# Quantized cross-attention followed by a top-2 LoRA mixture feed-forward block

A Trainium2 kernel in raw Bass, and a series of changes to it. Each change is traced through the code, then its result is given.

A preparation stage projects queries, keys and values in 50 steps over three-deep rings, quantizes them and stores them to DRAM tensors. The attention stage runs 16 heads of 4 query blocks and 3 key bodies each: PE writes score tiles into a ring of three PSUM banks, ACT writes their exponentials into the ring `y`, Pool rounds those into `xh`, and PE accumulates both in `ACC`. Between score tiles PE runs 26 jobs per body in `s1_buf` (PSUM banks 0 to 3) for the next head's row maxima, and DVE reduces them. The last stage projects the attention output, adds the residual, routes each token to two of eight experts and runs the feed-forward layers, with its weights loaded by SP during the last head. Every engine runs its own program, and counted semaphores alone order them.

## The inputs

The reference program's inputs, by name, type and shape:

~~~text
x: float32 [16, 100, 256]
ctx_2048: float32 [16, 1444, 256]
L0_xattn_Wq: float32 [256, 256]
L0_xattn_bq: float32 [256]
L0_xattn_Wkv: float32 [256, 512]
L0_xattn_bkv: float32 [512]
L0_xattn_Wp: float32 [256, 256]
L0_xattn_bp: float32 [256]
L0_ffn_Wr: float32 [256, 8]
L0_ffn_br: float32 [8]
L0_ffn_W1: float32 [256, 1024]
L0_ffn_b1: float32 [1024]
L0_ffn_W2: float32 [1024, 256]
L0_ffn_b2: float32 [256]
L0_ffn_A1: float32 [8, 16, 256]
L0_ffn_B1: float32 [8, 1024, 16]
L0_ffn_A2: float32 [8, 16, 1024]
L0_ffn_B2: float32 [8, 256, 16]
~~~

## The kernel

This version passes the check below. Parts that the changes do not touch are left out, as marked.

~~~python
from contextlib import ExitStack
import concourse.bass as bass
import numpy as np
from concourse import mybir
F32 = mybir.dt.float32
BF16 = mybir.dt.bfloat16
F16 = mybir.dt.float16
ALU = mybir.AluOpType
ACT = mybir.ActivationFunctionType
AX = mybir.AxisListType
RMAX = bass.bass_isa.ReduceOp.max
ds = bass.ds
P = 128
BATCH, SEQ, D = 16, 100, 256
H, HD = 16, 16
NQ = BATCH * SEQ
NK = 16 * 1444
E, R, FF = 8, 16, 1024
DC = D // P
FC = FF // P
LORA_SCALE = 2.0
EPS = 1e-5
QMAX = 127.0
PMAX = 255.0
SMIN = 1e-8
RNE = 12582912.0
INT_STEP = 2.0 ** -24
QT_TILES = 13
NQP = QT_TILES * P
XTILES = 16
TPS = 4
STEP = TPS * P
Q_STEPS = XTILES // TPS
K_STEPS = NK // STEP
STEPS = Q_STEPS + K_STEPS + 1
RING = 3
LOOP_AT = Q_STEPS + 1
LOOP_N = (STEPS - 1 - RING - LOOP_AT) // RING
BODIES = 12
CHUNKS = 2 * BODIES
CSTEP = 962
CSIZE = NK - (CHUNKS - 1) * CSTEP
CHALF = CSIZE // 2
JOBS = 2 * QT_TILES
BLOCKS, BODY_C = 4, 3
QB = NQ // BLOCKS
GROUPS, GT = 15, 4
BTILES = GROUPS * GT
TILES = BODY_C * BTILES + 1
LASTK = NK - P
DUP = BODY_C * BTILES * P - LASTK
YR = 5
LAG_SUM, LAG_PV = 1, 2
S2_RING = 3
SINGLE = (2, 6, 10, 14)
JOBS_AT = [1 if s in SINGLE else 2 for s in range(GROUPS)]
REGION = BTILES * P
REGIONS = [(0, REGION), (REGION, REGION), (2 * REGION, NK - 2 * REGION)]
KROWS = ((0, 0), (16, 0), (32, 0), (48, 1), (64, 1), (80, 2))
QROWS = ((0, 0), (16, 1), (32, 2), (48, 0), (64, 1), (80, 0))
NROW = 6 * HD
MROW = NROW + 3
SROWS = (0, 16, 32, 64, 80, 96)
HALVES = ((0, 48), (64, 112))
QS_PARTS = ((0, 7), (7, QT_TILES))
VCH = 20
VPARTS = GROUPS // 5
SLOTS_BLOCK = BODY_C * JOBS + 2
SLOTS_HEAD = BLOCKS * SLOTS_BLOCK + 2
assert sum(JOBS_AT) == JOBS and CSIZE % 2 == 0 and DUP == 64
assert Q_STEPS + 1 + RING * LOOP_N <= STEPS - 2
EPI_SLOT = 6
ITEMS = FC * E
BATCH_I = 8
AR, CR = 4, 16
R_STEPS = 8 + 2 * 9 + 1
class Step:
    def __init__(self, first, i=None):
        self.first, self.i = first, i
        self.n = first if i is None else first + RING * i
        self.r = first % RING
    def uses(self, since):
        u = (self.first - since) // RING + 1
        return u if self.i is None else u + self.i
    def __add__(self, k):
        return Step(self.first + k, self.i)
def prep_slots(eng, slot):
    for k in range(-1, LOOP_AT):
        slot(Step(k))
    with eng.Fori(0, LOOP_N) as i:
        for s in range(RING):
            slot(Step(LOOP_AT + s, i))
    for k in range(LOOP_AT + RING * LOOP_N, STEPS + 1):
        slot(Step(k))
def has(k, first=0):
    return k.i is not None or first <= k.first < STEPS
def build(nc, x, ctx, Wq, bq, Wkv, bkv, Wp, bp, Wr, br, W1, b1, W2, b2, A1, B1, A2, B2, out):
    stack = ExitStack()
    with stack:
        def sem(name):
            return stack.enter_context(nc.semaphore(name))
        def dram(name, shape, dt):
            return nc.dram_tensor(name, shape, dt, kind="Internal").ap()
        def tensors(st):
            return lambda name, shape, dt: st.enter_context(nc.sbuf_tensor(name, shape, dt))
# ... lines 106 to 112 left out
        psum = stack.enter_context(nc.psum_tensor("psum", [P, 8, 512], F32))
# ... lines 114 to 117 left out
        ones_x = sb("ones_x", [P, HD + 1], F32)
        sel = sb("sel", [P, HD + 1], F32)
        vabs = sb("vabs", [P, D], F32)
        vscale = sb("vscale", [P, D], F32)
        vinv = sb("vinv", [P, D], F32)
        vmax = sb("vmax", [P, D], F32)
        qint = sb("qint", [P, QT_TILES, D], BF16)
        qintT = sb("qintT", [P, DC, NQP], BF16)
        qstep = sb("qstep", [P, H, XTILES], F32)
        O = sb("O", [SEQ, BLOCKS * H + 1, BLOCKS, HD], F32)
        with ExitStack() as st:
            sb = tensors(st)
            src = sb("src", [P, RING, TPS, D], F32)
            srcT = sb("srcT", [P, RING, DC, STEP], F32)
            kv = sb("kv", [P, RING, TPS, 2 * D], F32)
            kq = sb("kq", [P, RING, TPS * H, HD], F32)
            kscale = sb("kscale", [P, RING, TPS * H], F32)
            kinv = sb("kinv", [P, RING, TPS * H], F32)
            part = [sb(f"part{i}", [P, RING, DC, STEP], BF16) for i in range(3)]
# ... lines 137 to 145 left out
        with ExitStack() as st:
            sb = tensors(st)
            K3 = sb("K3", [P, 2, NK], BF16)
            QT = sb("QT", [P, 3, NQP], BF16)
            QS = sb("QS", [P, NQP], BF16)
# ... lines 151 to 158 left out
            rsum = sb("rsum", [SEQ, BLOCKS], F32)
            with ExitStack() as st2:
                sb = tensors(st2)
                y = sb("y", [P, YR, GT, QB], F32)
                yx = sb("yx", [P, QB], F32)
                xh = sb("xh", [P, YR, GT, QB], F16)
                xhx = sb("xhx", [P, QB], F16)
            with ExitStack() as st2:
                sb = tensors(st2)
                vin = sb("vin", [P, VCH, D], F32)
                vo = sb("vo", [P, H, VCH, HD], F16)
                vinx = sb("vinx", [P, D], F32)
                vox = sb("vox", [P, H, HD], F16)
        with ExitStack() as st:
            sb = tensors(st)
            a1 = sb("a1", [P, D], F32)
            a2 = sb("a2", [P, FF], F32)
            b1n = sb("b1n", [P, FC, E, R], F32)
            b2n = sb("b2n", [P, DC, 2, 4, 32], F32)
            wp = sb("wp", [P, DC, D], F32)
            bp_r = sb("bp_r", [SEQ, D], F32)
            wr = sb("wr", [P, DC, E], F32)
            br_r = sb("br_r", [SEQ, E], F32)
            sel_e = sb("sel_e", [E, E, P], F32)
            w1 = sb("w1", [P, DC, FF], F32)
            w2 = sb("w2", [P, FC, D], F32)
            b1c = sb("b1c", [P, FC], F32)
            b2_r = sb("b2_r", [E, D], F32)
            mask_d = sb("mask_d", [P, E], F32)
            iota_i = sb("iota_i", [SEQ, E], mybir.dt.int32)
            x1 = sb("x1", [SEQ, BATCH, D], F32)
            st2n = sb("st2n", [SEQ, 3, BATCH], F32)
            hT = sb("hT", [P, DC, NQ], F32)
            lg = sb("lg", [SEQ, 4, BATCH, E], F32)
            lgs = sb("lgs", [SEQ, 2, BATCH], F32)
            iota_e = sb("iota_e", [SEQ, E], F32)
            combT = sb("combT", [E, NQ], F32)
            combS = sb("combS", [E, QB], F32)
            combB = sb("combB", [P, E, QB], F32)
# ... lines 198 to 204 left out
            res = sb("res", [SEQ, BLOCKS, D], F32)
            with ExitStack() as st2:
                sb = tensors(st2)
                attn = sb("attn", [SEQ, BATCH, D], F32)
                sq2 = sb("sq2", [SEQ, BATCH, D], F32)
                oT = sb("oT", [P, DC, QB], F32)
            with ExitStack() as st2:
                sb = tensors(st2)
                act_a = sb("act_a", [P, AR, QB], F32)
# ... lines 214 to 256 left out
        def wait_prep_stores(eng):
            for r in range(RING):
                last = Step(STEPS - 1 - (STEPS - 1 - r) % RING)
                eng.wait_ge(k_stored[r], 48 * last.uses(r))
                eng.wait_ge(v_stored[r], 16 * last.uses(Q_STEPS + (r - Q_STEPS) % RING))
        def kv_psum(j):
            return psum[:, 2 + j, :]
        ct_psum, kt_psum = psum[:, 0:2, :], psum[:, 6:8, :]
        def qi_psum(c):
            return psum[:, 2 * c:2 * c + 2, :].rearrange("p a n -> p (a n)").bitcast(BF16)
        def s1_buf(n):
            return psum[:, 2 * (n % 2):2 * (n % 2) + 2, :]
        def s2_bank(j):
            return psum[:, 4 + j % S2_RING, 0:QB]
        ACC = psum[:, 7, 0:QB]
        def block_of(h, b):
            return BLOCKS * h + b
        def groups_before(h, b, c):
            return BODY_C * GROUPS * block_of(h, b) + GROUPS * c
        def tiles_before(h, b, c):
            return TILES * block_of(h, b) + 1 + BTILES * c
        def body_of(h, b, c):
            return BODIES * h + BODY_C * b + c
        PRO_SLOTS = BODIES * JOBS + 2
        def s1_at(h, b, c, pass1):
            if pass1:
                return PRO_SLOTS + SLOTS_HEAD * h + SLOTS_BLOCK * b + JOBS * c
            return PRO_SLOTS + SLOTS_HEAD * (H - 1) + 2 * b
        def bodies(eng, body, head_start=lambda h, pass1: None):
            with eng.Fori(0, H - 1) as h:
                head_start(h, True)
                with eng.Fori(0, BLOCKS) as b:
                    body(h, b, 0, True)
                    with eng.Fori(1, BODY_C) as c:
                        body(h, b, c, True, later=True)
                body(h, None, None, True)
            head_start(H - 1, False)
            with eng.Fori(0, BLOCKS) as b:
                body(H - 1, b, 0, False)
                with eng.Fori(1, BODY_C) as c:
                    body(H - 1, b, c, False, later=True)
        FW = 16 * (10 + E + E * DC)
        T2 = psum[:, 4:6, 0:QB]
        def item(i):
            pair, e, f2 = i // (2 * E), i % (2 * E) // 2, i % 2
            return 2 * pair + f2, e, 2 * (pair % 2) + f2
        def pool_after(pool):
            with pool.Fori(0, BLOCKS) as b:
                for i in range(ITEMS):
                    f, e, _ = item(i)
                    pool.wait_ge(c_made, AR + ITEMS * b + i + 1)
                    if e == 0:
                        if i < 2:
                            pool.wait_ge(block_done, b)
                        pool.sem_inc(pool_passed, 1)
                        pool.tensor_scalar(mix[:, f, :], act_c[:, i % CR, :], 1.0, 0.0, ALU.mult, ALU.add)\
                            .then_inc(mixed, 1)
                    else:
                        pool.wait_ge(mixed, CR + ITEMS * b + i - 1)
                        pool.tensor_tensor(mix[:, f, :], mix[:, f, :], act_c[:, i % CR, :], ALU.add).then_inc(mixed, 1)
        def act_after(act):
# ... lines 318 to 334 left out
            act.activation(combT[:].rearrange("p (b n) -> p b n", b=BLOCKS), psum[0:E, 0:4, 0:QB], ACT.Copy)\
                .then_inc(combT_ready, 1)
            with act.Fori(0, BLOCKS) as b:
                for e in range(E):
                    act.wait_ge(comb_spread, E * b + e + 1)
# ... lines 340 to 344 left out
                    act.wait_ge(p_ready, ITEMS * b + i + 1)
                    act.wait_ge(c_made, ITEMS * b + i + 1)
                    act.activation(act_a[:, i % AR, :], psum[:, bank, 0:QB], ACT.Gelu_apprx_tanh, bias=b1c[:, f:f + 1])\
                        .then_inc(a_ready, 1)
                act.wait_ge(t2_done_c, CR // BATCH_I + (ITEMS // BATCH_I) * (b + 1))
                act.wait_ge(block_done, b)
                act.activation(t2s[:], T2, ACT.Copy).then_inc(t2_copied, 1)
        def dve_after(dve):
            dve.wait_ge(x1_in, 16)
            dve.wait_ge(loads_done, 1)
            dve.wait_ge(fw_in, FW)
            rows = O[:, 1:, :, :].rearrange("p (h b) s d -> p (b s) h d", h=H)
            for hh in range(H):
                last = dve.tensor_tensor(attn[:, :, hh * HD:(hh + 1) * HD], rows[:, :, hh, :],
                                         vscale[0:SEQ, hh * HD:(hh + 1) * HD].unsqueeze(1).to_broadcast([SEQ, BATCH, HD]),
                                         ALU.mult)
            last.then_inc(attn_ready, 1)
            dve.tensor_tensor(x1[:], x1[:], bp_r[:].unsqueeze(1).to_broadcast([SEQ, BATCH, D]), ALU.add)\
                .then_inc(ln2_step, 1)
# ... lines 364 to 393 left out
            def then(ins):
                nonlocal n
                n += 1
                ins.then_inc(r_step, 1)
                dve.wait_ge(r_step, n)
            def per_row(v):
                return v.unsqueeze(2).to_broadcast([SEQ, BATCH, E])
            p, q, s0 = lg[:, 1, :, :], lg[:, 0, :, :], lgs[:, 0, :]
            iota_b = iota_e[:].unsqueeze(1).to_broadcast([SEQ, BATCH, E])
            dve.wait_ge(logits, 1)
            dve.wait_ge(f_const, 3)
            then(dve.tensor_tensor(lg[:, 0, :, :], psum[0:SEQ, 4, 0:BATCH * E].rearrange("p (t e) -> p t e", e=E),
                                   br_r[:].unsqueeze(1).to_broadcast([SEQ, BATCH, E]), ALU.add))
# ... lines 407 to 414 left out
            for k in range(2):
# ... lines 416 to 421 left out
                if k == 0:
                    then(dve.tensor_copy(lg[:, 3, :, :], q))
                else:
                    then(dve.tensor_tensor(lg[:, 3, :, :], lg[:, 3, :, :], q, ALU.add))
                then(dve.tensor_scalar(q, q, -2.0, None, ALU.mult))
                then(dve.tensor_tensor(lg[:, 2, :, :], lg[:, 2, :, :], q, ALU.add))
            then(dve.tensor_tensor(lg[:, 3, :, :], lg[:, 3, :, :], p, ALU.mult))
            dve.memset(T2, 0.0).then_inc(comb_ready, 1)
            with dve.Fori(0, BLOCKS) as b:
                dve.wait_ge(combT_ready, 1)
                dve.tensor_copy(combS[:], combT[:, ds(b * QB, QB)]).then_inc(combS_ready, 1)
                dve.wait_ge(t1_ready, b + 1)
                for e in range(E):
                    last = dve.tensor_scalar(t1d[:, e, :], psum[:, 6, 0:QB], mask_d[:, e:e + 1], None, ALU.mult)
                last.then_inc(t1d_ready, 1)
                for i in range(ITEMS):
# ... lines 438 to 442 left out
                    if i % BATCH_I == 0:
                        dve.wait_ge(t2_done_c, (ITEMS // BATCH_I) * b + i // BATCH_I + 1)
                    dve.tensor_tensor(act_c[:, i % CR, :], act_a[:, i % AR, :], combB[:, e, :], ALU.mult)\
                        .then_inc(c_made, 1)
                dve.wait_ge(rows_ready, b + 1)
                dve.wait_ge(out_stored, 16 * b)
                dve.tensor_tensor(res[:], psum[0:SEQ, 6:8, :].rearrange("p a (s n) -> p (a s) n", n=D),
                                  x1[:, ds(BLOCKS * b, BLOCKS), :], ALU.add).then_inc(block_done, 1)
        def pe_after(pe):
            pe.wait_ge(loads_done, 1)
            pe.wait_ge(fw_in, FW)
            pe.wait_ge(s1_free, 2 + s1_at(H - 1, BLOCKS, 0, False) + 2)
            for c in range(DC):
                last = pe.transpose(psum[:, 0, c * P:(c + 1) * P], a1[:, c * P:(c + 1) * P], identf[:])
            last.then_inc(w_turned, 1)
            for c in range(FC):
                last = pe.transpose(psum[:, 1 + c // 4, c % 4 * P:(c % 4 + 1) * P], b1n[:, c, :, :].rearrange("p e r -> p (e r)"), identf[:])
            last.then_inc(w_turned, 1)
            for c in range(FC):
                last = pe.transpose(psum[:, 3 + c // 4, c % 4 * P:(c % 4 + 1) * P], a2[:, c * P:(c + 1) * P], identf[:])
            last.then_inc(w_turned, 1)
            for half in range(2):
                for c in range(DC):
                    last = pe.transpose(psum[:, 5, (half * DC + c) * P:(half * DC + c + 1) * P],
                                        b2n[:, c, half, :, :].rearrange("p g r -> p (g r)"), identf[:])
            last.then_inc(w_turned, 1)
            pe.wait_ge(attn_ready, 1)
# ... lines 470 to 512 left out
            def t2_batch(b, k):
                pe.wait_ge(c_made, AR + ITEMS * b + BATCH_I * (k + 1))
                if k == 0:
                    pe.wait_ge(t2_copied, b)
                for f2 in range(2):
                    for g in range(4):
                        i = BATCH_I * k + 2 * g + f2
                        f, e, _ = item(i)
                        last = pe.matmul(psum[32 * g:32 * g + R, 4 + e // 4, 0:QB], a2T[:, f, e * R:(e + 1) * R],
                                         act_c[:, i % CR, :], start=(f == 0), stop=(f == FC - 1), skip_group_check=True)
                last.then_inc(t2_done_c, 1)
# ... lines 524 to 565 left out
        def _(sp):
# ... lines 567 to 573 left out
            def key_row(k):
                if k.i is None and k.first == STEPS - 1:
                    return NK - STEP
                return (k.n - Q_STEPS) * STEP
            def load(k):
                if not has(k, Q_STEPS):
                    return
                if k.i is not None or k.first >= Q_STEPS + RING:
                    sp.wait_ge(src_turned, k.n - RING + 1)
                sp.dma_start(src[:, k.r, :, :], ctx_rows[ds(key_row(k), STEP), :].rearrange("(t p) d -> p t d", p=P))\
                    .then_inc(src_in[k.r], 16)
            def store_v(k):
                if not has(k, Q_STEPS):
                    return
                sp.wait_ge(biased, TPS * (k.n + 1))
                if k.i is None and k.first == STEPS - 1:
                    sp.dma_start(v32_d[(TILES - 1) * P:TILES * P, :], kv[:, k.r, TPS - 1, D:2 * D])\
                        .then_inc(v_stored[k.r], 16)
                else:
                    sp.dma_start(v32_d[ds(key_row(k), STEP), :].rearrange("(t p) d -> p t d", p=P),
                                 kv[:, k.r, :, D:2 * D]).then_inc(v_stored[k.r], 16)
# ... lines 595 to 610 left out
            def slot(k):
                load(k + RING)
                store_v(k)
                store_k(k + -1)
# ... lines 615 to 620 left out
            sp.wait_ge(v_max, STEPS - Q_STEPS)
            def load_region(head, parity, r):
                at, size = REGIONS[r]
                for row, i in KROWS:
                    sp.dma_start(K3[row:row + HD, parity, at:at + size],
                                 kT_d[i, ds(head * HD, HD), at:at + size]).then_inc(k_in[r], 16)
            def load_q(head, ring):
                for row, i in QROWS:
                    sp.dma_start(QT[row:row + HD, ring, :], qT_d[i, ds(head * HD, HD), 0:NQP]).then_inc(q_in, 16)
            def load_qs(head, piece):
                first, end = QS_PARTS[piece]
                for row in SROWS:
                    sp.dma_start(QS[row:row + HD, first * P:end * P], qi_d[ds(head * HD, HD), first * P:end * P])\
                        .then_inc(qs_in[piece], 16)
            def load_k1(head, cp, j):
                for k, (top, end) in enumerate(HALVES):
                    keys = ds((2 * cp + j) * CSTEP + k * CHALF, CHALF)
                    sp.dma_start(K1[top:end, j, 0:CHALF], kT_d[:, ds(head * HD, HD), keys]).then_inc(k1_in[j], 16)
            def after_job(slot):
                sp.wait_ge(s1_ready, slot + 1)
            for piece in range(2):
                load_qs(0, piece)
            for j in range(2):
                load_k1(0, 0, j)
            for c in range(9):
                sp.wait_ge(vo_ready, c)
                sp.dma_start(vin[:], v32_d[ds(c * VCH * P, VCH * P), :].rearrange("(t p) d -> p t d", p=P))\
                    .then_inc(vin_in, 16)
                after_job(JOBS * c + QT_TILES - 1)
                load_k1(0, c + 1, 0)
                after_job(JOBS * c + JOBS - 1)
                load_k1(0, c + 1, 1)
                sp.wait_ge(vo_ready, c + 1)
                sp.dma_start(v_d.rearrange("(h c) p n -> c p h n", c=9)[ds(c, 1), :, :, :].rearrange("c p h n -> (c p) h n"),
                             vo[:].rearrange("p h t d -> p h (t d)")).then_inc(vo_stored, 16)
                if c in (0, 3):
                    if c == 3:
                        sp.wait_ge(q_in, 96)
                    load_q(c // 3, c // 3)
                if c < 6:
                    if c >= 3:
                        sp.wait_ge(k_in[c % 3], 96)
                    load_region(c // 3, c // 3, c % 3)
            sp.dma_start(vinx[:], v32_d[(TILES - 1) * P:TILES * P, :]).then_inc(vx_in, 16)
            sp.wait_ge(vx_zero, 1)
            sp.dma_start(vx_d.rearrange("h p d -> p h d"), vox[:]).then_inc(vx_stored, 16)
            for c in range(9, BODIES):
                after_job(JOBS * c + QT_TILES - 1)
                load_k1((c + 1) // BODIES, (c + 1) % BODIES, 0)
                if c == BODIES - 1:
                    after_job(JOBS * c + QT_TILES + QS_PARTS[0][1] - 1)
                    load_qs(1, 0)
# ... lines 673 to 681 left out
            def next_values(h, b, c, last, head_end):
                carry = 0 if last else (BODY_C * b + c + 1) // BODIES
                base = s1_at(h, b, c, True) + 2
                nxt = BODY_C * b + c + 1
                head = h + 1 + nxt // BODIES
                for q in range(VPARTS):
                    if not last and q == 0:
                        after_job(base + QT_TILES - 1)
                        load_k1(head % H, nxt % BODIES, 0)
                    if not last and q == 1 and head_end:
# ... lines 692 to 702 left out
            def load_ffn(part):
# ... lines 704 to 717 left out
                if part == 2:
                    sp.wait_ge(b2n_zero, 1)
                    for e in range(E):
                        for c in range(DC):
                            sp.dma_start(b2n[:, c, e // 4, e % 4, 0:R], B2[e, c * P:(c + 1) * P, :]).then_inc(fw_in, 16)
            def blocks(h, b, last, refill, ffn=False):
                head = (h if last else h + (b + 1) // BLOCKS)
                for c in range(BODY_C):
# ... lines 726 to 735 left out
            with sp.Fori(0, H - 1) as h:
                sp.wait_ge(q_in, 96 * (h + 2))
                load_q((h + 2) % H, (h + 2) % 3)
                with sp.Fori(0, BLOCKS - 1) as b:
                    blocks(h, b, False, False)
                blocks(h, BLOCKS - 1, False, True)
            for r in range(3):
                sp.wait_ge(k_in[r], 96 * (H + 1))
            blocks(H - 1, 0, True, False, ffn=True)
            with sp.Fori(1, BLOCKS) as b:
# ... lines 746 to 753 left out
            sp.sem_inc(loads_done, 1)
            sp.wait_ge(s1_free, 2 + s1_at(H - 1, BLOCKS, 0, False) + 2)
            sp.dma_start(x1[:], x.rearrange("b s d -> s b d")).then_inc(x1_in, 16)
            with sp.Fori(0, BLOCKS) as b:
# ... lines 758 to 761 left out
        def _(pool):
# ... lines 763 to 772 left out
            diag = dict(compare_op=ALU.not_equal, fill=1.0, base=0, pattern=[[-1, P]], channel_multiplier=1)
            pool.affine_select(out=identf[:], in_=identf[:], **diag).then_inc(ident_ready, 1)
            pool.affine_select(out=identb[:], in_=identb[:], **diag).then_inc(ident_ready, 1)
            for g in range(4):
                pool.affine_select(out=sel[:], in_=sel[:], compare_op=ALU.not_equal, fill=1.0,
                                   base=-32 * g, pattern=[[-1, HD + 1]], channel_multiplier=1).then_inc(zeroed, 1)
                pool.wait_ge(zeroed, 10 + g)
            pool.memset(ones_x[0:DUP, :], 0.0).then_inc(ident_ready, 1)
# ... lines 781 to 810 left out
            pool.wait_ge(v_scaled, 2)
            with pool.Fori(0, 9) as c:
                pool.wait_ge(vin_in, 16 * (c + 1))
                pool.tensor_tensor(vin[:], vin[:], vinv[:].unsqueeze(1).to_broadcast([P, VCH, D]), ALU.mult)\
                    .then_inc(vin_scaled, 1)
            pool.wait_ge(vx_in, 16)
            pool.tensor_tensor(vinx[:], vinx[:], vinv[:], ALU.mult).then_inc(vx_scaled, 1)
            pool.wait_ge(vx_round, 1)
            pool.memset(vox[0:DUP, :, :], 0.0).then_inc(vx_zero, 1)
            two_ones = float(np.array([0x3F803F80], np.uint32).view(np.float32)[0])
            for parity in range(2):
                pool.memset(K3[NROW:MROW, parity, :].bitcast(F32), two_ones).then_inc(ones_ready, 1)
            pool.wait_ge(vx_stored, 16)
            pool.wait_ge(vo_stored, 16 * 9)
            pool.wait_ge(ones_ready, 2)
            pool.memset(y[:, YR - LAG_SUM:YR, :, :], 1.0).then_inc(ring_init, 1)
            pool.memset(xh[:, YR - LAG_PV:YR, :, :], 0.0).then_inc(ring_init, 1)
            pool.wait_ge(ring_init, 2)
            def body(h, b, c, pass1, later=False):
                if b is None:
                    return
                if not later:
                    pool.wait_ge(exp_done, S2_RING + tiles_before(h, b, 0))
                    pool.wait_ge(pv_done_x, block_of(h, b))
                    pool.sem_inc(pool_passed, 1)
                    pool.tensor_scalar(xhx[:], yx[:], INT_STEP, 0.0, ALU.mult, ALU.add).then_inc(rounded_yx, 1)
                for g in range(GROUPS):
                    pool.wait_ge(exp_done, S2_RING + tiles_before(h, b, c) + GT * (g + 1))
                    pool.wait_ge(pv_done, groups_before(h, b, c) + g + 1)
                    pool.sem_inc(pool_passed, 1)
                    pool.tensor_scalar(xh[:, g % YR, :, :], y[:, g % YR, :, :], INT_STEP, 0.0, ALU.mult, ALU.add)\
                        .then_inc(rounded_y, 1)
            def ffn_constants(h, pass1):
                if pass1:
                    return
                for r in range(3):
                    pool.wait_ge(k_in[r], 96 * (H + 1))
                pool.memset(b2n[:], 0.0).then_inc(b2n_zero, 1)
                pool.iota(iota_i[:], pattern=[[1, E]], base=0, channel_multiplier=0).then_inc(f_const, 1)
                pool.memset(sel_e[:], 0.0).then_inc(f_zero, 1)
                pool.memset(mask_d[:], 0.0).then_inc(f_zero, 1)
                pool.wait_ge(f_zero, 2)
                pool.affine_select(out=sel_e[:], in_=sel_e[:], compare_op=ALU.not_equal, fill=1.0, base=0,
                                   pattern=[[-1, E], [0, P]], channel_multiplier=1).then_inc(f_const, 1)
                seen = 2
                for step, value in ((0, 1.0), (1, -1.0)):
                    for r in range(R):
                        m = mask_d[:, step:E]
                        pool.affine_select(out=m, in_=m, compare_op=ALU.not_equal, fill=value, base=-r,
                                           pattern=[[-R, E - step]], channel_multiplier=1).then_inc(f_zero, 1)
                        seen += 1
                        pool.wait_ge(f_zero, seen)
                pool.sem_inc(f_const, 1)
            bodies(pool, body, ffn_constants)
            pool_after(pool)
        @block.scalar
        def _(act):
            act.wait_ge(ln_step, 6)
            act.activation(stat[:, 2, :], stat[:, 1, :], ACT.Sqrt).then_inc(ln_root, 1)
            act.wait_ge(weights_in, 64)
            act.mul(wq[:], wq[:], HD ** -0.5).then_inc(wq_scaled, 1)
            act.mul(bq_r[:], bq_r[:], HD ** -0.5).then_inc(wq_scaled, 1)
            def slot(k):
# ... lines 874 to 892 left out
            def mt_copy(head, at):
                act.wait_ge(s1_ready, at + 2)
                act.wait_ge(m_in, 16 * head)
                act.activation(mT[:], psum[0:3 * QT_TILES, 0, :].bitcast(BF16)[:, 0:P], ACT.Copy)\
                    .then_inc(mt_copied, 1)
                act.wait_ge(mt_copied, head + 1)
                act.sem_inc(s1_free, 2)
                act.dma_start(QT[NROW:MROW, head % 3, :].rearrange("r (t c) -> r t c", c=P), mT[:]).then_inc(m_in, 16)
# ... lines 901 to 906 left out
            act.wait_ge(table_ready, 1)
            def body(h, b, c, pass1, later=False):
                if b is None:
                    mt_copy(h + 1, s1_at(h, BLOCKS, 0, True))
                    return
                if not later:
                    act.wait_ge(s2_ready, tiles_before(h, b, 0))
                    act.wait_ge(summed_x, block_of(h, b))
                    act.wait_ge(rounded_yx, block_of(h, b))
                    act.activation(yx[:], s2_bank(S2_RING - 1), ACT.Exp).then_inc(exp_done, 1)
                for s in range(GROUPS):
                    if not later and s == LAG_PV:
# ... lines 919 to 924 left out
                    for j in range(GT):
                        act.wait_ge(s2_ready, tiles_before(h, b, c) + GT * s + j + 1)
                        act.activation(y[:, s % YR, j, :], s2_bank(GT * s + j), ACT.Exp).then_inc(exp_done, 1)
            bodies(act, body)
            act.wait_ge(summed, YR + groups_before(H, 0, 0))
# ... lines 930 to 934 left out
        def _(dve):
# ... lines 936 to 1013 left out
            def job(cp, t, j, at, n):
                dve.wait_ge(s1_ready, at + n + 1)
                dve.tensor_reduce(mpart[:, t, ds(2 * cp + j, 1)], s1_buf(n)[:, :, 0:CHALF], AX.XY, ALU.max)\
                    .then_inc(s1_free, 1)
# ... lines 1018 to 1049 left out
            def outputs(B, at, n):
                dve.wait_ge(s1_ready, at + n + 2)
                view = s1_buf(n)[0:SEQ, 0, 0:32 * BLOCKS].rearrange("p (s k) -> p s k", k=32)
                dve.reciprocal(rsum[:], view[:, :, HD]).then_inc(rsum_done, 1)
                dve.wait_ge(rsum_done, B + 1)
                dve.tensor_tensor(O[:, ds(B, 1), :, :].rearrange("p a s d -> p (a s) d"), view[:, :, 0:HD],
                                  rsum[:].unsqueeze(2).to_broadcast([SEQ, BLOCKS, HD]), ALU.mult).then_inc(s1_free, 2)
            def body(h, b, c, pass1, later=False):
                if b is None:
                    maxima(h + 1, s1_at(h, BLOCKS, 0, True))
# ... lines 1060 to 1078 left out
        def _(pe):
# ... lines 1080 to 1126 left out
            last.then_inc(qi_turned, 1)
            def job(head, cp, t, j, at, n, first=False):
                if t == 0:
                    pe.wait_ge(k1_in[j], 32 * (BODIES * head + cp + 1))
                for piece in range(2):
                    if first and j == 0 and t == QS_PARTS[piece][0]:
                        pe.wait_ge(qs_in[piece], 96 * (head + 1))
                pe.wait_ge(s1_free, at + n + 1)
                for k in range(2):
                    top, end = HALVES[k]
                    last = pe.matmul(s1_buf(n)[:, k, 0:CHALF], QS[top:end, t * P:(t + 1) * P], K1[top:end, j, 0:CHALF],
                                     start=True, stop=True)
                last.then_inc(s1_ready, 1)
            def maxima(head, at):
                pe.wait_ge(m3_ready, head + 1)
                pe.wait_ge(s1_free, at + 2)
                pe.transpose(psum[0:3 * QT_TILES, 0, :].bitcast(BF16)[:, 0:P], m3[:].rearrange("p a t -> p (a t)"),
                             identb[:]).then_inc(s1_ready, 2)
# ... lines 1145 to 1147 left out
            pe.wait_ge(rest0, STEPS)
            pe.sem_inc(s1_free, 2)
            pe.sem_inc(exp_done, S2_RING)
            pe.sem_inc(summed, YR - LAG_SUM)
            pe.sem_inc(rounded_y, YR)
            pe.sem_inc(pv_done, YR - LAG_PV)
            with pe.Fori(0, BODIES) as cp:
                for n in range(JOBS):
                    job(0, cp, n % QT_TILES, n // QT_TILES, JOBS * cp, n, first=True)
            maxima(0, PRO_SLOTS - 2)
            pe.wait_ge(ones_ready, 2)
            pe.wait_ge(ring_init, 2)
            pe.wait_ge(v_in[VPARTS - 1], 16)
            def turn_out(B, at, n):
                pe.wait_ge(evicted, B + 1)
                pe.wait_ge(s1_free, at + n + 1)
                for s in range(BLOCKS):
                    last = pe.matmul(s1_buf(n)[0:SEQ, 0, 32 * s:32 * s + HD + 1], acc_s[:, s * SEQ:(s + 1) * SEQ], sel[:],
                                     start=True, stop=True, skip_group_check=True)
                last.then_inc(s1_ready, 2)
            def sum_group(T, g, start):
                if g >= 0:
                    pe.wait_ge(exp_done, S2_RING + T + GT * (g + 1))
                for j in range(GT):
                    last = pe.matmul(ACC[32 * j:32 * j + HD + 1, :], ones[:], y[:, g % YR, j, :],
                                     start=(start and j > 0), stop=True, skip_group_check=True)
                last.then_inc(summed, 1)
            def value_group(before, g):
                if g >= 0 and g % 5 == 0:
                    pe.wait_ge(v_in[g // 5], 16 * (before + 1))
                pe.wait_ge(rounded_y, YR + g + 1 + GROUPS * before)
                for j in range(GT):
                    last = pe.matmul(ACC[32 * j:32 * j + HD, :], vwin[:, g % GROUPS // 5, GT * (g % 5) + j, :],
                                     xh[:, g % YR, j, :],
                                     start=False, stop=True, skip_group_check=True)
                last.then_inc(pv_done, 1)
            def body(h, b, c, pass1, later=False):
                if b is None:
                    maxima(h + 1, s1_at(h, BLOCKS, 0, True))
                    return
                at = s1_at(h, b, c, pass1)
                if later:
                    at = at + 2
                T = tiles_before(h, b, c)
                queries = QT[0:MROW, h % 3, ds(b * QB, QB)]
                done = extra = 0
                def score_tile(s, j):
                    if s < GROUPS:
                        t = GT * s + j
                        pe.wait_ge(exp_done, T + t + 1)
                        pe.matmul(s2_bank(t), K3[0:MROW, h % 2, ds(c * REGION + t * P, P)], queries,
                                  start=True, stop=True).then_inc(s2_ready, 1)
                def next_jobs(count):
                    nonlocal done
                    for _ in range(count if pass1 else 0):
                        job(h + 1, BODY_C * b + c, done % QT_TILES, done // QT_TILES, at, done + extra, not later)
                        done += 1
                for s in range(GROUPS):
                    if s == 0 and not later:
                        pe.wait_ge(exp_done, T + S2_RING - 1)
                        pe.matmul(s2_bank(S2_RING - 1), K3[0:MROW, h % 2, LASTK:NK], queries, start=True, stop=True)\
                            .then_inc(s2_ready, 1)
                    score_tile(s, 0)
                    score_tile(s, 1)
                    next_jobs(JOBS_AT[s])
                    score_tile(s, 2)
                    score_tile(s, 3)
                    g = s - LAG_SUM
                    if not later and g == 1:
                        pe.wait_ge(evicted, block_of(h, b) + 1)
                        pe.wait_ge(exp_done, S2_RING + T)
                        pe.matmul(ACC[0:HD + 1, :], ones_x[:], yx[:], start=True, stop=True, skip_group_check=True)\
                            .then_inc(summed_x, 1)
                        sum_group(T, 0, True)
                    if later or g != 0:
                        sum_group(T, g, False)
                    g = s - LAG_PV
                    if not later and g == 1:
                        pe.wait_ge(vxw_in, 16 * (block_of(h, b) + 1))
                        pe.wait_ge(rounded_yx, block_of(h, b) + 1)
                        pe.matmul(ACC[0:HD, :], vxw[:], xhx[:], start=False, stop=True,
                                  skip_group_check=True).then_inc(pv_done_x, 1)
                        value_group(body_of(h, b, c), 0)
                    if later or g != 0:
                        value_group(body_of(h, b, c), g)
                    if not later and s == EPI_SLOT:
                        turn_out(block_of(h, b), at, done)
                        extra = 2
            def head_start(h, pass1):
                pe.wait_ge(m_in, 16 * (h + 1))
                pe.wait_ge(q_in, 96 * (h + 1))
                for r in range(3):
                    pe.wait_ge(k_in[r], 96 * (h + 1))
                pe.sem_inc(pe_passed, 1)
            bodies(pe, body, head_start)
            pe.wait_ge(exp_done, S2_RING + tiles_before(H, 0, 0) - 1)
            for g in range(-LAG_SUM, 0):
                sum_group(0, g, False)
            for g in range(-LAG_PV, 0):
                value_group(body_of(H, 0, 0), g)
            turn_out(BLOCKS * H, s1_at(H - 1, BLOCKS, 0, False), 0)
            pe_after(pe)
_INS = ['x', 'ctx_2048', 'L0_xattn_Wq', 'L0_xattn_bq', 'L0_xattn_Wkv', 'L0_xattn_bkv', 'L0_xattn_Wp', 'L0_xattn_bp',
        'L0_ffn_Wr', 'L0_ffn_br', 'L0_ffn_W1', 'L0_ffn_b1', 'L0_ffn_W2', 'L0_ffn_b2', 'L0_ffn_A1', 'L0_ffn_B1',
        'L0_ffn_A2', 'L0_ffn_B2']
_OUTS = [((16, 100, 256), 'float32')]
def kernel(**inputs):
    import numpy as _np
    import concourse.bacc as _bacc
    from concourse import mybir as _mybir
    from concourse.bass_utils import run_bass_kernel_spmd as _run
    nc = _bacc.Bacc("TRN2", target_bir_lowering=False, num_devices=1)
    arrays, args = {}, []
    for name in _INS:
        a = _np.ascontiguousarray(inputs[name])
        arrays[f"in_{name}_dram"] = a
        args.append(nc.dram_tensor(f"in_{name}_dram", a.shape, _mybir.dt.from_np(a.dtype), kind="ExternalInput").ap())
    for i, (shape, dtype) in enumerate(_OUTS):
        dt = _mybir.dt.from_np(_np.dtype(dtype))
        args.append(nc.dram_tensor(f"out_{i}_dram", shape, dt, kind="ExternalOutput").ap())
    build(nc, *args)
    r = _run(nc, [arrays], core_ids=[0])
    got = tuple(r.results[0][f"out_{i}_dram"] for i in range(len(_OUTS)))
    return got[0]
~~~

## The check

Each version is built for the chip and then run in the instruction-level simulator with its race detector on. The run must end, and the outputs must be finite and agree with the reference within bounds. A version can fail by a data race (a PSUM bank conflict among them), a semaphore race, a deadlock, NaN or inf, wrong values, a read of memory that it has not written, or a refusal by the build. The simulator fills memory that was never written with NaN and refuses most reads of bytes that still belong to an earlier tile.

## Change 1, to the kernel above

This one passes the check and is taken as given; a later change starts from it.

~~~diff
--- before.py
+++ after.py
@@ -52,8 +52,7 @@
 YR = 5
 LAG_SUM, LAG_PV = 1, 2
 S2_RING = 3
-SINGLE = (2, 6, 10, 14)
-JOBS_AT = [1 if s in SINGLE else 2 for s in range(GROUPS)]
+JOBS_AT = [2] * 10 + [1] * 4 + [2]
 REGION = BTILES * P
 REGIONS = [(0, REGION), (REGION, REGION), (2 * REGION, NK - 2 * REGION)]
 KROWS = ((0, 0), (16, 0), (32, 0), (48, 1), (64, 1), (80, 2))
@@ -69,7 +68,7 @@
 SLOTS_HEAD = BLOCKS * SLOTS_BLOCK + 2
 assert sum(JOBS_AT) == JOBS and CSIZE % 2 == 0 and DUP == 64
 assert Q_STEPS + 1 + RING * LOOP_N <= STEPS - 2
-EPI_SLOT = 6
+EPI_SLOT = 13
 ITEMS = FC * E
 BATCH_I = 8
 AR, CR = 4, 16
@@ -124,6 +123,10 @@
         qint = sb("qint", [P, QT_TILES, D], BF16)
         qintT = sb("qintT", [P, DC, NQP], BF16)
         qstep = sb("qstep", [P, H, XTILES], F32)
+        b2n = sb("b2n", [P, DC, 2, 4, 32], F32)
+        sel_e = sb("sel_e", [E, E, P], F32)
+        mask_d = sb("mask_d", [P, E], F32)
+        iota_i = sb("iota_i", [SEQ, E], mybir.dt.int32)
         O = sb("O", [SEQ, BLOCKS * H + 1, BLOCKS, HD], F32)
         with ExitStack() as st:
             sb = tensors(st)
@@ -174,18 +177,14 @@
             a1 = sb("a1", [P, D], F32)
             a2 = sb("a2", [P, FF], F32)
             b1n = sb("b1n", [P, FC, E, R], F32)
-            b2n = sb("b2n", [P, DC, 2, 4, 32], F32)
             wp = sb("wp", [P, DC, D], F32)
             bp_r = sb("bp_r", [SEQ, D], F32)
             wr = sb("wr", [P, DC, E], F32)
             br_r = sb("br_r", [SEQ, E], F32)
-            sel_e = sb("sel_e", [E, E, P], F32)
             w1 = sb("w1", [P, DC, FF], F32)
             w2 = sb("w2", [P, FC, D], F32)
             b1c = sb("b1c", [P, FC], F32)
             b2_r = sb("b2_r", [E, D], F32)
-            mask_d = sb("mask_d", [P, E], F32)
-            iota_i = sb("iota_i", [SEQ, E], mybir.dt.int32)
             x1 = sb("x1", [SEQ, BATCH, D], F32)
             st2n = sb("st2n", [SEQ, 3, BATCH], F32)
             hT = sb("hT", [P, DC, NQ], F32)
@@ -642,15 +641,19 @@
                 load_qs(0, piece)
             for j in range(2):
                 load_k1(0, 0, j)
-            for c in range(9):
+            def load_vin(c):
                 sp.wait_ge(vo_ready, c)
                 sp.dma_start(vin[:], v32_d[ds(c * VCH * P, VCH * P), :].rearrange("(t p) d -> p t d", p=P))\
                     .then_inc(vin_in, 16)
+            load_vin(0)
+            for c in range(9):
                 after_job(JOBS * c + QT_TILES - 1)
                 load_k1(0, c + 1, 0)
                 after_job(JOBS * c + JOBS - 1)
                 load_k1(0, c + 1, 1)
                 sp.wait_ge(vo_ready, c + 1)
+                if c < 8:
+                    load_vin(c + 1)
                 sp.dma_start(v_d.rearrange("(h c) p n -> c p h n", c=9)[ds(c, 1), :, :, :].rearrange("c p h n -> (c p) h n"),
                              vo[:].rearrange("p h t d -> p h (t d)")).then_inc(vo_stored, 16)
                 if c in (0, 3):
@@ -817,6 +820,22 @@
             pool.tensor_tensor(vinx[:], vinx[:], vinv[:], ALU.mult).then_inc(vx_scaled, 1)
             pool.wait_ge(vx_round, 1)
             pool.memset(vox[0:DUP, :, :], 0.0).then_inc(vx_zero, 1)
+            pool.memset(b2n[:], 0.0).then_inc(b2n_zero, 1)
+            pool.iota(iota_i[:], pattern=[[1, E]], base=0, channel_multiplier=0).then_inc(f_const, 1)
+            pool.memset(sel_e[:], 0.0).then_inc(f_zero, 1)
+            pool.memset(mask_d[:], 0.0).then_inc(f_zero, 1)
+            pool.wait_ge(f_zero, 2)
+            pool.affine_select(out=sel_e[:], in_=sel_e[:], compare_op=ALU.not_equal, fill=1.0, base=0,
+                               pattern=[[-1, E], [0, P]], channel_multiplier=1).then_inc(f_const, 1)
+            seen = 2
+            for step, value in ((0, 1.0), (1, -1.0)):
+                for r in range(R):
+                    m = mask_d[:, step:E]
+                    pool.affine_select(out=m, in_=m, compare_op=ALU.not_equal, fill=value, base=-r,
+                                       pattern=[[-R, E - step]], channel_multiplier=1).then_inc(f_zero, 1)
+                    seen += 1
+                    pool.wait_ge(f_zero, seen)
+            pool.sem_inc(f_const, 1)
             two_ones = float(np.array([0x3F803F80], np.uint32).view(np.float32)[0])
             for parity in range(2):
                 pool.memset(K3[NROW:MROW, parity, :].bitcast(F32), two_ones).then_inc(ones_ready, 1)
@@ -840,28 +859,7 @@
                     pool.sem_inc(pool_passed, 1)
                     pool.tensor_scalar(xh[:, g % YR, :, :], y[:, g % YR, :, :], INT_STEP, 0.0, ALU.mult, ALU.add)\
                         .then_inc(rounded_y, 1)
-            def ffn_constants(h, pass1):
-                if pass1:
-                    return
-                for r in range(3):
-                    pool.wait_ge(k_in[r], 96 * (H + 1))
-                pool.memset(b2n[:], 0.0).then_inc(b2n_zero, 1)
-                pool.iota(iota_i[:], pattern=[[1, E]], base=0, channel_multiplier=0).then_inc(f_const, 1)
-                pool.memset(sel_e[:], 0.0).then_inc(f_zero, 1)
-                pool.memset(mask_d[:], 0.0).then_inc(f_zero, 1)
-                pool.wait_ge(f_zero, 2)
-                pool.affine_select(out=sel_e[:], in_=sel_e[:], compare_op=ALU.not_equal, fill=1.0, base=0,
-                                   pattern=[[-1, E], [0, P]], channel_multiplier=1).then_inc(f_const, 1)
-                seen = 2
-                for step, value in ((0, 1.0), (1, -1.0)):
-                    for r in range(R):
-                        m = mask_d[:, step:E]
-                        pool.affine_select(out=m, in_=m, compare_op=ALU.not_equal, fill=value, base=-r,
-                                           pattern=[[-R, E - step]], channel_multiplier=1).then_inc(f_zero, 1)
-                        seen += 1
-                        pool.wait_ge(f_zero, seen)
-                pool.sem_inc(f_const, 1)
-            bodies(pool, body, ffn_constants)
+            bodies(pool, body)
             pool_after(pool)
         @block.scalar
         def _(act):
~~~

## Change 2, on top of change 1

~~~diff
--- before.py
+++ after.py
@@ -350,7 +350,6 @@
                 act.activation(t2s[:], T2, ACT.Copy).then_inc(t2_copied, 1)
         def dve_after(dve):
             dve.wait_ge(x1_in, 16)
-            dve.wait_ge(loads_done, 1)
             dve.wait_ge(fw_in, FW)
             rows = O[:, 1:, :, :].rearrange("p (h b) s d -> p (b s) h d", h=H)
             for hh in range(H):
@@ -448,7 +447,6 @@
                 dve.tensor_tensor(res[:], psum[0:SEQ, 6:8, :].rearrange("p a (s n) -> p (a s) n", n=D),
                                   x1[:, ds(BLOCKS * b, BLOCKS), :], ALU.add).then_inc(block_done, 1)
         def pe_after(pe):
-            pe.wait_ge(loads_done, 1)
             pe.wait_ge(fw_in, FW)
             pe.wait_ge(s1_free, 2 + s1_at(H - 1, BLOCKS, 0, False) + 2)
             for c in range(DC):
@@ -1163,9 +1161,7 @@
                     last = pe.matmul(s1_buf(n)[0:SEQ, 0, 32 * s:32 * s + HD + 1], acc_s[:, s * SEQ:(s + 1) * SEQ], sel[:],
                                      start=True, stop=True, skip_group_check=True)
                 last.then_inc(s1_ready, 2)
-            def sum_group(T, g, start):
-                if g >= 0:
-                    pe.wait_ge(exp_done, S2_RING + T + GT * (g + 1))
+            def sum_group(g, start):
                 for j in range(GT):
                     last = pe.matmul(ACC[32 * j:32 * j + HD + 1, :], ones[:], y[:, g % YR, j, :],
                                      start=(start and j > 0), stop=True, skip_group_check=True)
@@ -1216,9 +1212,9 @@
                         pe.wait_ge(exp_done, S2_RING + T)
                         pe.matmul(ACC[0:HD + 1, :], ones_x[:], yx[:], start=True, stop=True, skip_group_check=True)\
                             .then_inc(summed_x, 1)
-                        sum_group(T, 0, True)
+                        sum_group(0, True)
                     if later or g != 0:
-                        sum_group(T, g, False)
+                        sum_group(g, False)
                     g = s - LAG_PV
                     if not later and g == 1:
                         pe.wait_ge(vxw_in, 16 * (block_of(h, b) + 1))
@@ -1240,7 +1236,7 @@
             bodies(pe, body, head_start)
             pe.wait_ge(exp_done, S2_RING + tiles_before(H, 0, 0) - 1)
             for g in range(-LAG_SUM, 0):
-                sum_group(0, g, False)
+                sum_group(g, False)
             for g in range(-LAG_PV, 0):
                 value_group(body_of(H, 0, 0), g)
             turn_out(BLOCKS * H, s1_at(H - 1, BLOCKS, 0, False), 0)
~~~

This change removes the `loads_done` waits from `dve_after` and `pe_after` and the `exp_done` wait from `sum_group`. Two things are to be checked: whether the `exp_done` waits in `score_tile` order every `y` write before the `sum_group` matmul that reads it, and whether the remaining waits order all loads before the first instructions of `dve_after` and `pe_after` that depend on them.

`act` adds 1 to `exp_done` per tile, in tile order on a queue that the Trainium skill's page "PSUM — Partial Sum Buffer" calls strict FIFO, and `pe` adds `S2_RING` = 3 at the start. In slot s, `score_tile(s, 3)` waits for T + 4s + 4, so tiles 0 to 4s of the body are in `y`. The `sum_group` after it reads group s - 1, which ends at tile 4s - 1. At s = 2 of a first body, group 0 is read too; it needs T + 7 and T + 12 has been waited for. Group -1 at s = 0 needs at most T + 3, under a wait of T + 4. The tail waits for 11587, all 11584 tiles. Each read is covered.

The load that raises `x1_in` is issued by `sp` after `sp.sem_inc(loads_done, 1)`, so `dve.wait_ge(x1_in, 16)` already follows every wait ahead of that line.

The first transposes of `pe_after` read `a1`, `b1n`, `a2` and `b2n`, counted by `fw_in` up to `FW` = 544, and write only `psum`, which no load touches. Both heads stay ordered.

Verdict: it passes the check.

Result: the version passed the check.

## Change 3, on top of change 2

~~~diff
--- before.py
+++ after.py
@@ -52,7 +52,8 @@
 YR = 5
 LAG_SUM, LAG_PV = 1, 2
 S2_RING = 3
-JOBS_AT = [2] * 10 + [1] * 4 + [2]
+SINGLE = (2, 6, 10, 14)
+JOBS_AT = [1 if s in SINGLE else 2 for s in range(GROUPS)]
 REGION = BTILES * P
 REGIONS = [(0, REGION), (REGION, REGION), (2 * REGION, NK - 2 * REGION)]
 KROWS = ((0, 0), (16, 0), (32, 0), (48, 1), (64, 1), (80, 2))
@@ -68,7 +69,7 @@
 SLOTS_HEAD = BLOCKS * SLOTS_BLOCK + 2
 assert sum(JOBS_AT) == JOBS and CSIZE % 2 == 0 and DUP == 64
 assert Q_STEPS + 1 + RING * LOOP_N <= STEPS - 2
-EPI_SLOT = 13
+EPI_SLOT = 6
 ITEMS = FC * E
 BATCH_I = 8
 AR, CR = 4, 16
@@ -350,6 +351,7 @@
                 act.activation(t2s[:], T2, ACT.Copy).then_inc(t2_copied, 1)
         def dve_after(dve):
             dve.wait_ge(x1_in, 16)
+            dve.wait_ge(loads_done, 1)
             dve.wait_ge(fw_in, FW)
             rows = O[:, 1:, :, :].rearrange("p (h b) s d -> p (b s) h d", h=H)
             for hh in range(H):
@@ -447,6 +449,7 @@
                 dve.tensor_tensor(res[:], psum[0:SEQ, 6:8, :].rearrange("p a (s n) -> p (a s) n", n=D),
                                   x1[:, ds(BLOCKS * b, BLOCKS), :], ALU.add).then_inc(block_done, 1)
         def pe_after(pe):
+            pe.wait_ge(loads_done, 1)
             pe.wait_ge(fw_in, FW)
             pe.wait_ge(s1_free, 2 + s1_at(H - 1, BLOCKS, 0, False) + 2)
             for c in range(DC):
~~~

This change restores the spread `SINGLE` slots, `EPI_SLOT` 6 and both `loads_done` waits, and leaves `sum_group` without its own `exp_done` wait. Two things are to be checked: whether PE and DVE number the `s1_buf` slots alike around `turn_out` and `outputs`, and whether `score_tile`'s `exp_done` waits cover each `y` slot that `sum_group` reads.

With `SINGLE = (2, 6, 10, 14)` the entries of `JOBS_AT` up to slot 6 are 2, 2, 1, 2, 2, 2, 1, so `pe` calls `turn_out` with `done` = 12. It waits for `s1_free` at `at` + 13, writes bank 0 through `s1_buf(12)` and lifts `s1_ready` to `at` + 14. `outputs` at slot 12 waits for `at + n + 2`, the same `at` + 14, reads that bank and returns 2. `extra = 2` makes the next job slot 14, and a block takes 78 + 2 = 80 slots, which is `SLOTS_BLOCK`. Both constants hold the values printed in the kernel above, and no slot line of `pe` or `dve` differs from it, so the two engines number alike.

`score_tile(s, 3)` waits for `exp_done` at T + 4s + 4. Three of that count are the starting `S2_RING`, so 4s + 1 tiles of the body are written, and `sum_group` reads group s - 1, tiles 4s - 4 to 4s - 1. Group -1 at s = 0 needs T + 3 in a later body and T + 2 in a first one; T + 4 has been waited for. At s = 2 of a first body group 0 is read too, under T + 12, and the tail's `sum_group` follows `exp_done` at 11587, all 11584 tiles.

Verdict: it passes the check.

Result: the version passed the check.

## Change 4, on top of change 2

~~~diff
--- before.py
+++ after.py
@@ -350,6 +350,7 @@
                 act.activation(t2s[:], T2, ACT.Copy).then_inc(t2_copied, 1)
         def dve_after(dve):
             dve.wait_ge(x1_in, 16)
+            dve.wait_ge(loads_done, 1)
             dve.wait_ge(fw_in, FW)
             rows = O[:, 1:, :, :].rearrange("p (h b) s d -> p (b s) h d", h=H)
             for hh in range(H):
@@ -447,6 +448,7 @@
                 dve.tensor_tensor(res[:], psum[0:SEQ, 6:8, :].rearrange("p a (s n) -> p (a s) n", n=D),
                                   x1[:, ds(BLOCKS * b, BLOCKS), :], ALU.add).then_inc(block_done, 1)
         def pe_after(pe):
+            pe.wait_ge(loads_done, 1)
             pe.wait_ge(fw_in, FW)
             pe.wait_ge(s1_free, 2 + s1_at(H - 1, BLOCKS, 0, False) + 2)
             for c in range(DC):
~~~

This change puts the `loads_done` wait back at the start of `dve_after` and `pe_after` and alters nothing else. Two things are to be checked: whether `sp` reaches `sem_inc(loads_done, 1)` without needing a signal that comes after either wait, and whether the waits at the head of `dve_after` order the `attn` writes after every earlier use of those bytes.

In `sp`'s program `sp.sem_inc(loads_done, 1)` precedes the final `s1_free` wait, and the `x1` load follows both. `dve_after` opens with `dve.wait_ge(x1_in, 16)`, so `loads_done` is already 1 when DVE reaches the added wait, and no signal of `dve_after` can be one that `sp` needs earlier. The printed waits of `sp` ahead of that line are on its own loads (`q_in`, `k_in`), on `src_turned`, `biased`, `v_max`, `s1_ready`, `vo_ready` and `vx_zero`, and on `b2n_zero`, which `pool` raises before `bodies(pool, body)`. The kernel above holds the same wait as the first line of `pe_after`, with the same `sp` lines from `with sp.Fori(0, H - 1) as h:` on. No circle closes.

The final `s1_free` value is 2 + 314 + 15 * 322 + 8 + 2 = 5156, reached by the last `outputs`. That instruction waits for the tail `turn_out`, which `pe` issues after its last `sum_group` and `value_group`, behind `exp_done` at 11587 and `rounded_y` at 2885. The `attn` writes follow these through `x1_in`, and `sp`'s load waits through `loads_done`.

Verdict: it passes the check.

Result: the version passed the check.

## Change 5, to the kernel above

~~~diff
--- before.py
+++ after.py
@@ -449,7 +449,6 @@
                 dve.tensor_tensor(res[:], psum[0:SEQ, 6:8, :].rearrange("p a (s n) -> p (a s) n", n=D),
                                   x1[:, ds(BLOCKS * b, BLOCKS), :], ALU.add).then_inc(block_done, 1)
         def pe_after(pe):
-            pe.wait_ge(loads_done, 1)
             pe.wait_ge(fw_in, FW)
             pe.wait_ge(s1_free, 2 + s1_at(H - 1, BLOCKS, 0, False) + 2)
             for c in range(DC):
~~~

This change removes the `loads_done` wait from the start of `pe_after`, leaving the waits on `fw_in` and `s1_free` there. Two things are to be checked: whether `fw_in` at `FW` implies that every load into `a1`, `b1n`, `a2` and `b2n` has landed, and whether the waits left order the first transposes after the last attention access to the `psum` banks they write.

`FW = 16 * (10 + E + E * DC)` is 16 * 34 = 544: ten loads for `Wp`, `bp`, `Wr`, `br`, `W1`, `b1`, `W2`, `b2`, `A1` and `A2`, eight for `B1` and sixteen for `B2`. Each adds 16. The Trainium skill's page "DMA: Bandwidth & Descriptors" states that an engine's increment lands only after its data, so 544 leaves none of the 34 outstanding. The transposes read these tensors and `identf`, and they write no SBUF byte that another load could be filling.

They write bank 0 from `a1`, banks 1 and 2 from `b1n`, banks 3 and 4 from `a2`, and bank 5 from `b2n`. Banks 0 to 3 are `s1_buf`. Its releases total 2 at the start, 314 in the prologue, 15 * 322 for the heads, 8 for the last head and 2 for the tail: 5156, exactly the `s1_free` value that `pe_after` waits for. Banks 4 and 5 are score banks that `act` reads; `pe` passed `exp_done` at 3 + 181 * 64 = 11587 before the tail, so all 11584 reads had ended.

Verdict: it passes the check.

Result: the version passed the check.
